# A change to a kernel

A Trainium2 kernel in Tile. Each change is traced through the code before it is run; then its result is given, and at the end why.

## The inputs

From the reference program:

~~~python
kernel_name = 'mk_flamingo_gated_d2_seqx_r4_040c79'
~~~

The reference program's inputs, by name, type and shape:

~~~text
x: float32 [2, 1024, 256]
ctx_768: float32 [2, 154, 192]
g_xattn: float32 [2]
g_ffn: float32 [2]
L0_xattn_Wq: float32 [256, 1024]
L0_xattn_Wk: float32 [192, 1024]
L0_xattn_Wv: float32 [192, 1024]
L0_xattn_Wo: float32 [1024, 256]
L0_xattn_bo: float32 [256]
L0_ffn_W1: float32 [8, 256, 1024]
L0_ffn_b1: float32 [8, 1024]
L0_ffn_W2: float32 [8, 512, 256]
L0_ffn_b2: float32 [8, 256]
L0_ffn_Wr: float32 [256, 8]
L0_ffn_br: float32 [8]
L1_xattn_Wq: float32 [256, 1024]
L1_xattn_Wk: float32 [192, 1024]
L1_xattn_Wv: float32 [192, 1024]
L1_xattn_Wout: float32 [1024, 256]
L1_xattn_bout: float32 [256]
L1_ffn_cn_w1: float32 [256, 256]
L1_ffn_cn_b1: float32 [256]
L1_ffn_cn_w2: float32 [256, 128]
L1_ffn_cn_b2: float32 [128]
L1_ffn_cn_w3: float32 [128, 64]
L1_ffn_cn_b3: float32 [64]
L1_ffn_cn_w4: float32 [64, 1]
L1_ffn_cn_b4: float32 [1]
L1_ffn_gc_w1: float32 [256, 128]
L1_ffn_gc_b1: float32 [128]
L1_ffn_gc_w2: float32 [128, 64]
L1_ffn_gc_b2: float32 [64]
L1_ffn_gc_w3: float32 [64, 1]
L1_ffn_gc_b3: float32 [1]
L1_ffn_adaptive_range: float32 [1]
~~~

## The kernel

This version passes the check below. Parts that the changes do not touch are left out, as marked.

~~~python
import math
from contextlib import ExitStack
import numpy as np
import concourse.bacc as _bacc
import concourse.bass as bass
import concourse.tile as _tile
from concourse import mybir
from concourse._compat import with_exitstack
from concourse.bass_utils import run_bass_kernel_spmd
F32 = mybir.dt.float32
F16 = mybir.dt.float16
I32 = mybir.dt.int32
U32 = mybir.dt.uint32
AF = mybir.ActivationFunctionType
ALU = mybir.AluOpType
AX = mybir.AxisListType
PSUM = bass.MemoryType.PSUM
DRAM = bass.MemoryType.DRAM
P = 128
D = 256
NTOK = 2048
NT = NTOK // P
NB = 2
KEYS = 308
UNITS = 8
UPAD = 320
NCH = UNITS * UPAD // P
EPS = 1e-5
NE = 8
HID = 512
MT = 2 * NTOK // P + NE - 1
FGAP = 3
QTR = UNITS // 2
SX = 16.0
SW = 64.0
SP = 4096.0
SU = 64.0
class Ordered:
    def __init__(self, tc, engine):
        self.tc, self.engine = tc, engine
    def __getattr__(self, name):
        f = getattr(self.engine, name)
        def call(*a, **k):
            ins = f(*a, **k)
            self.tc.keep_in_program_order(ins)
            return ins
        return call
class Engines:
    def __init__(self, tc):
        nc = tc.nc
        self.vector = Ordered(tc, nc.vector)
        self.scalar = Ordered(tc, nc.scalar)
        self.gpsimd = Ordered(tc, nc.gpsimd)
        self.tensor = Ordered(tc, nc.tensor)
        self.sync = nc.sync
class Plan:
    def __init__(self):
        self.slots, self.now, self.count = {}, -1, 0
    def at(self, slot, rank, f, *a):
        assert slot >= self.now
        self.slots.setdefault(slot, []).append((rank, self.count, f, a))
        self.count += 1
    def run(self):
        while self.slots:
            self.now += 1
            todo = self.slots.get(self.now, [])
            while todo:
                todo.sort(key=lambda e: e[:2])
                rank, _, f, a = todo.pop(0)
                f(*a)
            self.slots.pop(self.now, None)
class Kern:
    def __init__(self, ctx, tc, ins, out):
        self.ctx, self.tc, self.ins, self.out = ctx, tc, ins, out
        self.nc = self.pinned = Engines(tc)
    def free_order(self, on):
        self.nc = self.tc.nc if on else self.pinned
    def split_steps(self, hi, lo, src, scale, act=True):
        nc = self.nc
        def high():
            if act:
                nc.scalar.activation(hi, src, AF.Copy, scale=scale)
            else:
                nc.vector.tensor_scalar_mul(hi, src, scale)
        def low():
            nc.vector.scalar_tensor_tensor(lo, src, scale, hi, ALU.mult, ALU.subtract)
        return high, low
    def split(self, *a, **k):
        for f in self.split_steps(*a, **k):
            f()
    def mm3(self, ps, a, b, first=True, last=True):
        mm = self.nc.tensor.matmul
        mm(ps, a[0], b[0], start=first, stop=False)
        mm(ps, a[0], b[1], start=False, stop=False)
        mm(ps, a[1], b[0], start=False, stop=last)
    def consts(self):
        nc, tc, ins = self.nc, self.tc, self.ins
        cp = self.cp = self.ctx.enter_context(tc.tile_pool(name="const", bufs=1))
        self.nhalf = cp.tile([P, 1], F32, name="nhalf")
        nc.gpsimd.memset(self.nhalf, -0.5)
        g = cp.tile([P, 4], F32, name="gates")
        nc.sync.dma_start(g[:, 0:2], ins["g_xattn"].broadcast_to([P, 2]))
        nc.sync.dma_start(g[:, 2:4], ins["g_ffn"].broadcast_to([P, 2]))
        self.tg = cp.tile([P, 4], F32, name="tgates")
        nc.scalar.activation(self.tg, g, AF.Tanh)
        self.tgu = cp.tile([P, 2], F32, name="tgu")
        nc.vector.tensor_scalar_mul(self.tgu, self.tg[:, 0:2], SU / (SX * SW))
    def layernorm(self, pool, xt, hl):
        nc = self.nc
        st = pool.tile([P, 6], F32, name="ln_st")
        mv = pool.tile([P, 2], F32, name="ln_mv")
        rs = pool.tile([P, 1], F32, name="ln_rs")
        xn = pool.tile([P, D], F32, name="ln_xn")
        def moments():
            nc.vector.bn_stats(st, xt)
            nc.vector.bn_aggr(mv, st)
            nc.gpsimd.tensor_scalar(rs, mv[:, 1:2], EPS, 1.0 / (SX * SX), ALU.add, ALU.mult)
            nc.gpsimd.tensor_tensor(rs, rs, self.nhalf, ALU.pow)
        def scale():
            nc.vector.tensor_scalar(xn, xt, mv[:, 0:1], rs, ALU.subtract, ALU.mult)
        def high():
            nc.scalar.copy(hl[:, 0:D], xn)
        def low():
            nc.gpsimd.tensor_tensor(hl[:, D : 2 * D], xn, hl[:, 0:D], ALU.subtract)
        return moments, scale, high, low
    def load_ctx(self, wpool):
        nc, pool = self.nc, self.cp
        cT = self.ins["ctxT"]
        a = wpool.tile([P, KEYS], F32, name="ctx_a")
        b = wpool.tile([P, KEYS], F32, name="ctx_b")
        nc.sync.dma_start(a, cT[0:P])
        nc.sync.dma_start(b[0:64], cT[P:192])
        nc.sync.dma_start(b[64:128], cT[P:192])
        self.c1 = [pool.tile([P, KEYS], F16, name=f"c1_{i}") for i in range(2)]
        self.c2 = [pool.tile([P, KEYS], F16, name=f"c2_{i}") for i in range(2)]
        self.split(self.c1[0], self.c1[1], a, SX)
        self.split(self.c2[0], self.c2[1], b, SX)
    def ctx_weight(self, pool, w, pair):
        nc = self.nc
        s = slice(pair * D, (pair + 1) * D)
        a = pool.tile([P, D], F32, name="cw_a", bufs=2)
        b = pool.tile([P, D], F32, name="cw_b", bufs=2)
# ... lines 143 to 145 left out
        hi = pool.tile([P, D], F16, name="cw_hi", bufs=2)
        lo = pool.tile([P, D], F16, name="cw_lo", bufs=2)
        st = pool.tile([P, D], F16, name="cw_st", bufs=2)
        def convert():
            self.split(hi, lo, a, SW, act=False)
            nc.vector.tensor_scalar_mul(st, b, SW)
            nc.vector.scalar_tensor_tensor(st[64:128], b[64:128], SW, st[64:128], ALU.mult, ALU.subtract)
        return (hi, lo, st), convert
    def ctx_project(self, ps, w, i):
        mm = self.nc.tensor.matmul
        hi, lo, st = w
        s = slice(i * P, (i + 1) * P)
        o = ps[:, :KEYS]
        mm(o, hi[:, s], self.c1[0], start=True, stop=False)
        mm(o, hi[:, s], self.c1[1], start=False, stop=False)
        mm(o, lo[:, s], self.c1[0], start=False, stop=False)
        mm(o, st[:, s], self.c2[0], start=False, stop=False)
        mm(o, st[0:64, s], self.c2[1][0:64], start=False, stop=True)
    def place(self, dst, ps, u):
        sc = SX / (SX * SW)
        if len(dst) == 1:
            hi, lo = dst[0]
            self.split(hi[:, u, :KEYS], lo[:, u, :KEYS], ps[:, :KEYS], sc)
            return
        for b in range(2):
            hi, lo = dst[b]
            for h in range(2):
                r = slice(h * 64, h * 64 + 64)
                k = slice(h * 154, h * 154 + 154)
                self.split(hi[r, u, k], lo[r, u, k], ps[r, b * 154 : (b + 1) * 154], sc)
    def k_pair(self, layer, KT, pair, wpool, psp):
        w, convert = self.ctx_weight(wpool, self.ins[f"L{layer}_Wk"], pair)
        convert()
        for i in range(2):
            ps = psp.tile([P, 512], F32, name="ps_q")
            self.ctx_project(ps, w, i)
            self.place(KT, ps, 2 * pair + i)
    def v_pair(self, layer, VT, pair, wpool, psp):
        pool, name = psp
        pss = []
        w = {}
        def load():
            w["w"], convert = self.ctx_weight(wpool, self.ins[f"L{layer}_Wv"], pair)
            convert()
        def project():
            for i in range(2):
                ps = pool.tile([P, 512], F32, name=name)
                self.ctx_project(ps, w["w"], i)
                pss.append(ps)
        def evacuate():
            for i in range(2):
                self.place(VT, pss[i], i)
        return load, project, evacuate
    def wo_pair(self, layer, pair, wpool):
        nc = self.nc
        wo = wpool.tile([P, 2, D], F32, name="wo", bufs=2)
        nc.sync.dma_start(
            wo, self.ins[f"L{layer}_Wo"][pair * D : (pair + 1) * D].rearrange("(u p) d -> p u d", p=P)
        )
        wos = [wpool.tile([P, 2, D], F16, name=f"wo_{i}", bufs=2) for i in range(2)]
        self.split(wos[0], wos[1], wo, SW, act=False)
        return wos
    def u_pair(self, layer, U, VT, wos, pair, psp, name):
# ... lines 209 to 211 left out
        for cc, n in ((0, 2), (2, 1), (3, 2)):
            ps = psp.tile([P, 512], F32, name=name)
# ... lines 214 to 226 left out
    def load_wq(self, layer, pool, wpool):
        nc = self.nc
        ws = [pool.tile([P, 2, 1024], F16, name=f"wq_{i}") for i in range(2)]
        for c in range(4):
            s = slice(c * D, (c + 1) * D)
            w = wpool.tile([P, 2, D], F32, name="wq", bufs=2)
            nc.sync.dma_start(w, self.ins[f"L{layer}_Wq"][:, s].rearrange("(k p) d -> p k d", p=P))
            self.split(ws[0][:, :, s], ws[1][:, :, s], w, SW)
        return ws
    def attention(self, layer, KT, U, wq, bo, load_x, get_x, put_x, pools, extra=(), late=None):
        nc = self.nc
        nb = len(KT)
        G = 2 if layer == 0 else 1
# ... lines 240 to 243 left out
        Pb = [[pool.tile([P, UNITS, UPAD], F16, name=f"P{i}_{j}", bufs=1) for j in range(2)] for i in range(2)]
# ... lines 245 to 249 left out
        at = plan.at
        def prepare(t):
            blk, i = divmod(t, nblk)
            if i == 0:
                xTs[blk] = pool.tile([P, 4, nblk * P], F16, name="xT", bufs=2)
            xt = xs[t] = get_x(t)
            hl = xp.tile([P, 2 * D], F16, name="xhl")
            steps = self.layernorm(xp, xt, hl)
            def turn():
                steps[3]()
                nc.gpsimd.tensor_tensor(xt, xt, bo, ALU.add)
                nc.sync.dma_start(xTs[blk][:, :, i * P : (i + 1) * P], hl, transpose=True)
            return (*steps[:3], turn)
        def project(blk, up):
            if up == 0:
                qs[blk] = [pool.tile([P, UNITS, nblk * P], F16, name=f"q{i}", bufs=2) for i in range(2)]
            xT, q = xTs[blk], qs[blk]
            ps = psp.tile([P, 512], F32, name="ps_q")
            for j in range(2):
                u = 2 * up + j
                for k in range(2):
                    self.mm3(
                        ps[:, j * D : (j + 1) * D],
                        [w[:, k, u * P : (u + 1) * P] for w in wq],
                        [xT[:, k, :], xT[:, 2 + k, :]],
                        first=k == 0,
                        last=k == 1,
# ... lines 277 to 279 left out
        def scores(t, g):
# ... lines 281 to 283 left out
            if g == 0:
                Es[t] = (
                    pool.tile([P, UNITS, KEYS], F32, name="E", bufs=2),
                    pool.tile([P, UNITS * G], F32, name="nm", bufs=2),
                    pool.tile([P, UNITS * G], F32, name="sm", bufs=2),
                    pool.tile([P, UNITS * G], F32, name="rc", bufs=2),
                )
            pss_t[t, g] = ps = pss.tile([P, 2, 512], F32, name="ps_s")
# ... lines 292 to 294 left out
        def maxima(t, g):
            nm, ps = Es[t][1], pss_t[t, g]
            hs = slice(g * 2 * G, (g + 1) * 2 * G)
            nc.vector.tensor_reduce(
                nm[:, hs],
                ps[:, :, :KEYS].rearrange("p u (g k) -> p u g k", g=G),
                AX.X,
                ALU.max,
                negate=True,
            )
            nc.vector.tensor_scalar_mul(nm[:, hs], nm[:, hs], c)
        def exponent(t, g):
            E, nm, sm, rc = Es[t]
            ps = pss_t.pop((t, g))
            for j in range(2):
                for h in range(G):
                    i = (2 * g + j) * G + h
                    nc.scalar.activation(
                        E[:, 2 * g + j, h * keys : (h + 1) * keys],
                        ps[:, j, h * keys : (h + 1) * keys],
                        AF.Exp,
                        bias=nm[:, i : i + 1],
                        scale=c,
                        accum_out=sm[:, i : i + 1],
                    )
        def normalize(t, h):
            E, nm, sm, rc = Es[t]
            us = slice(4 * h, 4 * h + 4)
            hs = slice(4 * h * G, (4 * h + 4) * G)
            nc.vector.reciprocal(rc[:, hs], sm[:, hs])
            nc.vector.tensor_scalar_mul(rc[:, hs], rc[:, hs], SP)
            Ev = E[:, us, :].rearrange("p u (g k) -> p (u g) k", g=G)
            nc.gpsimd.tensor_tensor(Ev, Ev, rc[:, hs].unsqueeze(2).broadcast_to([P, 4 * G, keys]), ALU.mult)
        def high(t, h):
            us = slice(4 * h, 4 * h + 4)
            f = nc.vector.tensor_copy if h else nc.scalar.copy
            f(Pb[t % 2][0][:, us, :KEYS], Es[t][0][:, us, :])
        def low(t, h):
            E, Pt = Es[t][0], Pb[t % 2]
            us = slice(4 * h, 4 * h + 4)
            e = nc.gpsimd if h else nc.vector
            e.tensor_tensor(Pt[1][:, us, :KEYS], E[:, us, :], Pt[0][:, us, :KEYS], ALU.subtract)
        def turn_p(t, h):
            Pt = Pb[t % 2]
            if h == 0:
                PTs[t] = [late().tile([P, NCH, P], F16, name=f"PT{i}", bufs=2) for i in range(2)]
            us = slice(4 * h, 4 * h + 4)
            cs = slice(h * NCH // 2, (h + 1) * NCH // 2)
            for i in range(2):
                nc.sync.dma_start(
                    PTs[t][i][:, cs, :], Pt[i][:, us, :].rearrange("p u k -> p (u k)"), transpose=True
                )
        def weighted(t, g):
            b = t // (NT // NB) if nb == 2 else 0
            PT = PTs[t]
            if g == 0:
                pos[t] = pso.tile([P, 512], F32, name="ps_o")
            po = pos[t]
            for ch in range(5 * g, 5 * g + 5):
                self.mm3(
                    po[:, :D],
                    [a[:, ch, :] for a in PT],
                    [a[:, ch, :] for a in U[b]],
                    first=ch == 0,
                    last=ch == NCH - 1,
                )
            if g == 3:
                self.side = po[:, D:]
        front = 5
        def begin(t, slot):
            steps = prepare(t)
            steps[0]()
            at(slot + 2, 4, steps[1])
            at(slot + 3, 4, steps[2])
            at(slot + 4, 6, steps[3])
        def finish(t, slot):
            for d, rank, f in put_x(t, pos.pop(t)[:, :D], xs.pop(t)) or ():
                at(slot + d, rank, f)
        def start_q(blk, up, slot):
            hi, lo = project(blk, up)
            at(slot + 1, 4, hi)
            at(slot + 2, 4, lo)
        for t in range(NT):
            s = 4 * t
            for g in range(4):
                at(s + g, 1, scores, t, g)
                at(s + g, 5, maxima, t, g)
                at(s + g + 1, 0, exponent, t, g)
                at(s + 8 + g, 2, weighted, t, g)
            for h in range(2):
                e = s + 2 * h + 2
                at(e, 6, normalize, t, h)
                at(e + 2, 4, high, t, h)
                at(e + 3, 4, low, t, h)
                if late and e + 3 <= 7:
                    at(7, 11, turn_p, t, h)
                else:
                    at(e + 3, 7, turn_p, t, h)
            at(s + 12, 4, finish, t, s + 12)
            if t % nblk == 0 and t + nblk < NT:
                for up in range(4):
                    at(s + 2 * up + 1, 3, start_q, t // nblk + 1, up, s + 2 * up + 1)
            if t + front < NT:
                at(s, 7, begin, t + front, s)
            if t + front + 2 < NT:
                at(s, 6, load_x, t + front + 2)
        for t in range(min(front + 2, NT)):
            load_x(t)
        for t in range(4):
            for f in prepare(t):
                f()
        yield
        at(1, 7, begin, 4, 1)
        for up in range(QTR):
            for f in project(0, up):
                f()
        for slot, rank, f in extra:
            at(slot, rank, f)
        plan.run()
        yield
    def gated_bias(self, name, gate, pool):
        nc = self.nc
        b = pool.tile([P, D], F32, name=f"gb_{name}")
        nc.sync.dma_start(b, self.ins[name].broadcast_to([P, D]))
        nc.vector.tensor_scalar_mul(b, b, self.tg[:, gate : gate + 1])
        return b
    def layer0_attention(self, x_in, x_out, xsd, w1d, W2, right):
        nc, tc = self.nc, self.tc
        with ExitStack() as es:
            pool = lambda n, b=1, s=es, **k: s.enter_context(tc.tile_pool(name=n, bufs=b, **k))
            psp = pool("a0_psq", 2, space=PSUM)
            pss = pool("a0_pss", 2, space=PSUM)
            pso = pool("a0_pso", 2, space=PSUM)
            kb = ExitStack()
            k0 = pool("a0_kb0", s=kb, side="right")
            k1 = pool("a0_kb1")
            xp = pool("a0_x", 2)
            wk = pool("a0_work")
            tmp = ExitStack()
            wp = pool("a0_w", s=tmp)
            self.load_ctx(wp)
            KT = [[p.tile([P, UNITS, KEYS], F16, name=f"KT{b}_{i}") for i in range(2)] for b, p in enumerate((k0, k1))]
            U = [[p.tile([P, NCH, D], F16, name=f"U{b}_{i}") for i in range(2)] for b, p in enumerate((k0, k1))]
            VT = [
                [[wp.tile([P, 2, UPAD], F16, name=f"VT{r}{b}_{i}") for i in range(2)] for b in range(2)] for r in range(2)
            ]
            for hl in KT:
                for t in hl:
                    nc.gpsimd.memset(t, 0.0)
            xin = {}
            def load_x(t):
                xin[t] = xp.tile([P, D], F32, name="xin", bufs=12)
                nc.sync.dma_start(xin[t], x_in[t * P : (t + 1) * P, :])
            def put_x(t, ps, xb):
                xo = xp.tile([P, D], F32, name="xo")
                nc.vector.scalar_tensor_tensor(xo, ps, 1.0 / (SP * SU), xb, ALU.mult, ALU.add)
                nc.sync.dma_start(x_out[t * P : (t + 1) * P, :], xo)
                return self.route_tile(t, xp, pso, xo, xsd)
            extra = []
            wos = {}
            for p in range(QTR):
                load, project, evacuate = self.v_pair(0, VT[p % 2], p, wp, (pso, "ps_o"))
                def up(p=p):
                    for b in range(2):
                        self.u_pair(0, U[b], VT[p % 2][b], wos[p], p, pso, "ps_o")
                extra += [
                    (p, 4, load),
                    (p, 4, lambda p=p: wos.__setitem__(p, self.wo_pair(0, p, wp))),
                    (p + 1, 3, project),
                    (p + 1, 5, evacuate),
                    (p + 2, 3, up),
                ]
            extra.append((7, 9, tmp.close))
            st = {}
            def open_stage():
                st["p"] = pool("a0_stage")
                st["pt"] = pool("a0_pt")
            extra.append((7, 10, open_stage))
            def w1_steps(i):
                e, k, half = i // 4, i // 2 % 2, i % 2
                cols = slice(half * HID, (half + 1) * HID)
                T = {}
                def load():
                    T["w"] = st["p"].tile([P, HID], F32, name="raw", bufs=3)
                    nc.sync.dma_start(T["w"], self.ins["L0_W1"][e, k * P : (k + 1) * P, cols])
                    T["h"] = [st["p"].tile([P, HID], F16, name=f"w1_{j}", bufs=2) for j in range(2)]
                def store():
                    for j in range(2):
                        nc.sync.dma_start(w1d[j, e, k, :, cols], T["h"][j])
                low = lambda: self.split_steps(*T["h"], T["w"], SW)[1]()
                high = lambda: self.split_steps(*T["h"], T["w"], SW)[0]()
                return load, high, low, store
            for i in range(4 * NE):
                load, high, low, store = w1_steps(i)
                s = 8 + i
                extra += [(s, 8, load), (s + 2, 4, high), (s + 3, 4, low), (s + 3, 8, store)]
            def w2_steps(i):
                e, k = i // 2, slice(i % 2 * 2, i % 2 * 2 + 2)
                T = {}
                def load():
                    T["w"] = st["p"].tile([P, 2, D], F32, name="raw", bufs=3)
                    nc.sync.dma_start(
                        T["w"],
                        self.ins["L0_W2"][e, k.start * P : k.stop * P].rearrange("(k p) d -> p k d", p=P),
                    )
                low = lambda: self.split_steps(W2[0][:, e, k], W2[1][:, e, k], T["w"], SW)[1]()
                high = lambda: self.split_steps(W2[0][:, e, k], W2[1][:, e, k], T["w"], SW)[0]()
                return load, high, low
            def swap():
                kb.close()
                p = pool("w2", s=right, side="right", reuse_waits="tile")
                W2[:] = [p.tile([P, NE, HID // P, D], F16, name=f"W2_{i}") for i in range(2)]
            last = 4 * (NT // NB - 1) + 8 + 3
            extra.append((last, 9, swap))
            for i in range(2 * NE):
                load, high, low = w2_steps(i)
                s = last + 3 + i
                extra += [(s, 8, load), (s + 2, 4, high), (s + 3, 4, low)]
            bo = self.gated_bias("L0_bo", 0, k1)
            steps = self.attention(
                0, KT, U, (wq := []), bo, load_x, xin.pop, put_x, (wk, xp, psp, pss, pso), extra, lambda: st["pt"]
            )
            next(steps)
            for r in VT:
                for b in r:
                    for t in b:
                        nc.gpsimd.memset(t, 0.0)
            for p in range(QTR):
                self.k_pair(0, KT, p, wp, psp)
            wq += self.load_wq(0, k1, wp)
            next(steps)
    def context1(self, KT, VT, wpool, psp):
        nc = self.nc
        for t in VT:
            nc.gpsimd.memset(t[:, :, KEYS:], 0.0)
        for p in range(QTR):
            self.k_pair(1, [KT], p, wpool, psp)
        for p in range(QTR):
            for f in self.v_pair(1, [[t[:, 2 * p : 2 * p + 2] for t in VT]], p, wpool, (psp, "ps_q")):
                f()
    def layer1_attention(self, x1d, ysd, KT, VT, x3, o, sums):
        nc, tc = self.nc, self.tc
        with ExitStack() as es:
            pool = lambda n, b=1, s=es, **k: s.enter_context(tc.tile_pool(name=n, bufs=b, **k))
            psp = pool("a1_psq", 2, space=PSUM)
            pss = pool("a1_pss", 2, space=PSUM)
            pso = pool("a1_pso", 2, space=PSUM)
            kp = pool("a1_k")
            xp = pool("a1_x", 2)
            wk = pool("a1_work")
            bo = self.gated_bias("L1_bo", 1, kp)
            tmp = ExitStack()
            wp = pool("a1_w", s=tmp)
            st = {}
            def open_pt():
                tmp.close()
                st["pt"] = pool("a1_pt")
            xin = {}
            def load_x(t):
                x1 = xp.tile([P, D], F32, name="x1", bufs=7)
                nc.sync.dma_start(x1, x1d[t * P : (t + 1) * P, :])
                xin[t] = [x1]
                for k in range(2):
                    y = xp.tile([P, D], F32, name=f"yg{k}", bufs=7)
                    c = k * NT + t
                    nc.gpsimd.indirect_dma_start(
                        y, None, ysd, bass.IndirectOffsetOnAxis(self.slot[:, c : c + 1], 0)
                    )
                    xin[t].append(y)
            def get_x(t):
                x, *ys = xin.pop(t)
                for k, y in enumerate(ys):
                    xn = x3[:, t, :] if k else xp.tile([P, D], F32, name="xc")
                    nc.vector.scalar_tensor_tensor(xn, y, self.gate[:, k, t : t + 1], x, ALU.mult, ALU.add)
                    x = xn
                return x
            def put_x(t, ps, xb):
                nc.vector.scalar_tensor_tensor(x3[:, t, :], ps, 1.0 / (SP * SU), xb, ALU.mult, ALU.add)
                return self.ffn_tile(t, xp, pso, x3[:, t, :], o, sums)
            U = [kp.tile([P, NCH, D], F16, name=f"U1_{i}") for i in range(2)]
            wq = []
            steps = self.attention(
                1, [KT], [U], wq, bo, load_x, get_x, put_x, (wk, xp, psp, pss, pso), [(3, 0, open_pt)], lambda: st["pt"]
            )
            self.free_order(True)
            for p in range(QTR):
                wos = self.wo_pair(1, p, wp)
                self.u_pair(1, U, [t[:, 2 * p : 2 * p + 2] for t in VT], wos, p, pso, "ps_o")
            wq += self.load_wq(1, kp, wp)
            self.free_order(False)
            next(steps)
            next(steps)
    def moe_consts(self):
        nc, cp = self.nc, self.cp
        self.iota = cp.tile([P, P], F32, name="iota")
        nc.sync.dma_start(self.iota, self.ins["c_iota"])
        self.tok = cp.tile([P, NT], F32, name="tok")
        nc.sync.dma_start(self.tok, self.ins["c_tok"])
        self.tri = cp.tile([P, P], F16, name="tri")
        nc.sync.dma_start(self.tri, self.ins["c_tri"])
        self.tri8 = cp.tile([P, NE, NE], F32, name="tri8")
        nc.sync.dma_start(self.tri8, self.ins["c_tri8"])
        self.ones = cp.tile([P, P], F16, name="ones")
        nc.gpsimd.memset(self.ones, 1.0)
        self.br = cp.tile([P, NE], F32, name="br")
        nc.sync.dma_start(self.br, self.ins["L0_br"].broadcast_to([P, NE]))
        wr = cp.tile([P, 2, NE], F32, name="wr")
        nc.sync.dma_start(wr, self.ins["L0_Wr"].rearrange("(k p) e -> p k e", p=P))
        self.wr = [cp.tile([P, 2, NE], F16, name=f"wr{i}") for i in range(2)]
        self.split(self.wr[0], self.wr[1], wr, SW)
        self.logits = cp.tile([P, NT, NE], F32, name="logits")
        self.top = cp.tile([P, NT, NE], F32, name="top")
        self.topi = cp.tile([P, NT, NE], U32, name="topi")
    def side_ps(self, t, pso):
        return self.side if t + 2 < NT else pso.tile([P, 512], F32, name="ps_o")[:, D:]
    def route_tile(self, t, pool, pso, xt, xsd):
        nc = self.nc
        hl = pool.tile([P, 2 * D], F16, name="rhl")
        xT = pool.tile([P, 4, P], F16, name="rxT")
        steps = self.layernorm(pool, xt, hl)
        ps_l = {}
        def turn():
            steps[3]()
            nc.sync.dma_start(xsd[t * P : (t + 1) * P, :], hl)
            nc.sync.dma_start(xT, hl, transpose=True)
        def logits():
            ps = ps_l[0] = self.side_ps(t, pso)
            n = 0
            for k in range(2):
                for i in range(2):
                    for j in range(2):
                        nc.tensor.matmul(
                            ps[:, :NE], xT[:, 2 * i + k, :], self.wr[j][:, k, :], start=n == 0, stop=n == 7
                        )
                        n += 1
        def largest():
            ps = ps_l[0]
            lg = self.logits[:, t, :]
            nc.vector.scalar_tensor_tensor(lg, ps[:, :NE], 1.0 / (SX * SW), self.br, ALU.mult, ALU.add)
            nc.vector.max(self.top[:, t, :], lg)
            nc.vector.max_index(self.topi[:, t, :], self.top[:, t, :], lg)
        return tuple(zip((1, 3, 4, 5, 7, 8), (4, 4, 4, 6, 3, 4), (*steps[:3], turn, logits, largest)))
    def route(self, pool, psp):
        nc, cp = self.tc.nc, self.cp
        V = nc.vector
        st = lambda n, shape, dt=F32: pool.tile(shape, dt, name=n)
        idx = st("r_idx", [P, 2, NT])
        V.tensor_copy(idx, self.topi[:, :, 0:2].rearrange("p t k -> p k t"))
        iota8 = self.iota[:, :NE]
        oh = st("r_oh", [P, 2, NT, NE])
        for k in range(2):
            V.tensor_tensor(
                oh[:, k],
                idx[:, k, :].unsqueeze(2).broadcast_to([P, NT, NE]),
                iota8.unsqueeze(1).broadcast_to([P, NT, NE]),
                ALU.is_equal,
            )
        M = st("r_M", [P, NT * NE], F16)
        V.tensor_tensor(M, oh[:, 0].rearrange("p t e -> p (t e)"), oh[:, 1].rearrange("p t e -> p (t e)"), ALU.add)
        ps = psp.tile([P, 512], F32, name="ps_q")
        nc.tensor.matmul(ps[:, : NT * NE], self.tri, M, start=True, stop=False)
        for s in range(1, NT):
            nc.tensor.matmul(
                ps[:, s * NE : NT * NE], self.ones, M[:, : (NT - s) * NE], start=False, stop=s == NT - 1
            )
        pc = psp.tile([P, 512], F32, name="ps_q")
        for t in range(NT):
            nc.tensor.matmul(
                pc[:, :NE], self.ones, M[:, t * NE : (t + 1) * NE], start=t == 0, stop=t == NT - 1
            )
        cnt = st("r_cnt", [P, NE])
        V.tensor_copy(cnt, pc[:, :NE])
        cmp = st("r_cmp", [P, NE, NT])
        c128 = st("r_c128", [P, NT])
        V.tensor_scalar_mul(c128, self.iota[:, :NT], float(P))
        V.tensor_tensor(
            cmp,
            cnt.unsqueeze(2).broadcast_to([P, NE, NT]),
            c128.unsqueeze(1).broadcast_to([P, NE, NT]),
            ALU.is_gt,
        )
        tiles = st("r_tiles", [P, NE])
        V.tensor_reduce(tiles, cmp, AX.X, ALU.add)
        cum = st("r_cum", [P, NE, NE])
        V.tensor_tensor(cum, tiles.unsqueeze(1).broadcast_to([P, NE, NE]), self.tri8, ALU.mult)
        end = st("r_end", [P, NE])
        V.tensor_reduce(end, cum, AX.X, ALU.add)
        beg = st("r_beg", [P, NE])
        V.tensor_tensor(beg, end, tiles, ALU.subtract)
        ecmp = st("r_ecmp", [P, MT, NE])
        V.tensor_tensor(
            ecmp,
            end.unsqueeze(1).broadcast_to([P, MT, NE]),
            self.iota[:, :MT].unsqueeze(2).broadcast_to([P, MT, NE]),
            ALU.is_le,
        )
        ef = st("r_ef", [P, MT])
        V.tensor_reduce(ef, ecmp, AX.X, ALU.add)
        V.tensor_scalar_min(ef, ef, float(NE - 1))
        self.expert = cp.tile([P, MT], I32, name="expert")
        V.tensor_copy(self.expert, ef)
        pos = st("r_pos", [P, NT, NE])
        V.scalar_tensor_tensor(
            pos,
            beg.unsqueeze(1).broadcast_to([P, NT, NE]),
            float(P),
            ps[:, : NT * NE].rearrange("p (t e) -> p t e", e=NE),
            ALU.mult,
            ALU.add,
        )
        sel = st("r_sel", [P, 2, NT, NE])
        for k in range(2):
            V.tensor_tensor(sel[:, k], oh[:, k], pos, ALU.mult)
        slot = st("r_slot", [P, 2 * NT])
        V.tensor_reduce(slot, sel.rearrange("p k t e -> p (k t) e"), AX.X, ALU.add)
        self.slot = cp.tile([P, 2 * NT], I32, name="slot")
        V.tensor_copy(self.slot, slot)
        hi_i = st("r_hi_i", [P, 2 * NT], I32)
        V.tensor_single_scalar(hi_i, self.slot, 7, ALU.logical_shift_right)
        hi_f = st("r_hi_f", [P, 2 * NT])
        V.tensor_copy(hi_f, hi_i)
        lo_f = st("r_lo_f", [P, 2 * NT])
        V.scalar_tensor_tensor(lo_f, hi_f, -float(P), slot, ALU.mult, ALU.add)
        pi = psp.tile([P, 512], F32, name="ps_q")
        for c in range(2 * NT):
            row = pool.tile([P, P], F16, name="r_row", bufs=3)
            V.tensor_scalar(row, self.iota, lo_f[:, c : c + 1], None, ALU.is_equal)
            col = pool.tile([P, MT], F16, name="r_col", bufs=3)
            V.tensor_scalar(
                col,
                self.iota[:, :MT],
                hi_f[:, c : c + 1],
                self.tok[:, c % NT : c % NT + 1],
                ALU.is_equal,
                ALU.mult,
            )
            nc.tensor.matmul(pi[:, :MT], row, col, start=c == 0, stop=c == 2 * NT - 1)
        self.source = cp.tile([P, MT], I32, name="source")
        V.tensor_copy(self.source, pi[:, :MT])
        d = st("r_d", [P, NT])
        V.tensor_tensor(d, self.top[:, :, 1], self.top[:, :, 0], ALU.subtract)
        nc.scalar.activation(d, d, AF.Exp)
        s1 = st("r_s1", [P, NT])
        V.tensor_scalar_add(s1, d, 1.0)
        V.reciprocal(s1, s1)
        self.gate = cp.tile([P, 2, NT], F32, name="gate")
        g = self.tg[:, 2:3]
        V.tensor_scalar(self.gate[:, 0, :], s1, g, 1.0 / (SX * SW), ALU.mult, ALU.mult)
        V.tensor_tensor(self.gate[:, 1, :], self.gate[:, 0, :], d, ALU.mult)
    def load_biases(self, pool, wpool, psp):
        nc = self.nc
        sel = wpool.tile([NE, NE, P], F16, name="sel")
        nc.sync.dma_start(sel, self.ins["c_sel"])
        outs = []
        for n, width in (("b1", 2 * HID), ("b2", D)):
            raw = wpool.tile([NE, width], F32, name=f"{n}raw")
            nc.sync.dma_start(raw, self.ins[f"L0_{n}"])
            hl = [wpool.tile([NE, width], F16, name=f"{n}_{i}") for i in range(2)]
            self.split(hl[0], hl[1], raw, SW)
            b = pool.tile([P, NE, width], F32, name=n)
            flat = b.rearrange("p e h -> p (e h)")
            w = min(width, 512)
            for c in range(NE * width // 512):
                ps = psp.tile([P, 512], F32, name="ps_q")
                for i in range(512 // w):
                    e, s = divmod(c * 512 + i * w, width)
                    for j in range(2):
                        nc.tensor.matmul(
                            ps[:, i * w : (i + 1) * w], sel[:, e, :], hl[j][:, s : s + w], start=j == 0, stop=j == 1
                        )
                nc.scalar.activation(flat[:, c * 512 : (c + 1) * 512], ps, AF.Copy, scale=SX)
            outs.append(b)
        return outs
    def experts(self, pool, psh, psy, weights, xsd, ysd):
        nc = self.nc
        W1, W2, b1, b2 = weights
        ET = mybir.EngineType
        why = "the expert index is clamped to 0..7 when it is made"
        def row(w, e, *rest):
            return w[(slice(None), bass.ds(e, 1), *rest)].rearrange("p o f -> p (o f)")
        live = {}
        def fetch(j):
            xg = pool.tile([P, 2 * D], F16, name="xg", bufs=3)
            nc.gpsimd.indirect_dma_start(
                xg, None, xsd, bass.IndirectOffsetOnAxis(self.source[:, j : j + 1], 0)
            )
            live[j] = {"xg": xg}
        def turn(j):
            L = live[j]
            L["xT"] = pool.tile([P, 4, P], F16, name="xgT", bufs=3)
            nc.sync.dma_start(L["xT"], L["xg"], transpose=True)
        def hidden(j):
            L = live[j]
            e = L["e"] = self.tc.nc.values_load(
                self.expert[0:1, j : j + 1],
                engines=[ET.PE, ET.DVE],
                min_val=0,
                max_val=NE - 1,
                skip_runtime_bounds_check_because=why,
            )
            xT = L["xT"]
            for half in range(2):
                ps = L[half] = psh.tile([P, HID], F32, name=f"ps_h{half}")
                s = slice(half * HID, (half + 1) * HID)
                for k in range(2):
                    self.mm3(
                        ps,
                        [xT[:, k, :], xT[:, 2 + k, :]],
                        [row(w, e, k, s) for w in W1],
                        first=k == 0,
                        last=k == 1,
                    )
        def gate(j):
            L = live[j]
            a = pool.tile([P, HID], F32, name="m_a", bufs=2)
            nc.vector.tensor_tensor(a, L[0], row(b1, L["e"], slice(0, HID)), ALU.add)
            sl = pool.tile([P, HID], F32, name="m_s", bufs=2)
            nc.scalar.activation(sl, a, AF.Silu, scale=1.0 / (SX * SW))
            g = L["g"] = pool.tile([P, HID], F32, name="m_g", bufs=2)
            nc.vector.tensor_tensor(g, L[1], row(b1, L["e"], slice(HID, 2 * HID)), ALU.add)
            nc.gpsimd.tensor_tensor(g, g, sl, ALU.mult)
        def high(j):
            L = live[j]
            hl = L["hl"] = pool.tile([P, 2, HID], F16, name="m_hl", bufs=2)
            nc.scalar.activation(hl[:, 0], L["g"], AF.Copy, scale=SX / (SX * SW))
        def low(j):
            L = live[j]
            hl = L["hl"]
            nc.vector.scalar_tensor_tensor(hl[:, 1], L["g"], SX / (SX * SW), hl[:, 0], ALU.mult, ALU.subtract)
            L["aT"] = pool.tile([P, 8, P], F16, name="m_aT", bufs=2)
            nc.sync.dma_start(L["aT"], hl.rearrange("p i h -> p (i h)"), transpose=True)
        def output(j):
            L = live[j]
            ps = L["y"] = psy.tile([P, 512], F32, name="ps_y")
            for k in range(4):
                self.mm3(
                    ps[:, :D],
                    [L["aT"][:, k, :], L["aT"][:, 4 + k, :]],
                    [row(w, L["e"], k, slice(0, D)) for w in W2],
                    first=k == 0,
                    last=k == 3,
                )
        def store(j):
            L = live.pop(j)
            y = pool.tile([P, D], F32, name="m_y", bufs=3)
            nc.vector.tensor_tensor(y, L["y"][:, :D], row(b2, L["e"], slice(0, D)), ALU.add)
            nc.sync.dma_start(ysd[j * P : (j + 1) * P, :], y)
        steps = (
            (turn, 2),
            (high, -2),
            (gate, -1),
            (fetch, 3),
            (low, -2),
            (store, -4),
            (hidden, 0),
            (output, -3),
# ... lines 851 to 855 left out
    def ffn_consts(self, pool, wpool):
        nc, ins = self.tc.nc, self.ins
        self.cn = {}
        w = wpool.tile([P, 2, 256], F32, name="cnr_w1")
        nc.sync.dma_start(w, ins["cn_w1"].rearrange("(k p) m -> p k m", p=P))
        self.cn["w1"] = [pool.tile([P, 2, 256], F16, name=f"cn_w1_{i}") for i in range(2)]
        self.split(*self.cn["w1"], w, SW)
        for n, kt, m in (("w2", 2, 128), ("w3", 1, 64)):
            self.cn[n] = pool.tile([P, kt, m], F32, name=f"cn_{n}")
            nc.sync.dma_start(self.cn[n], ins[f"cn_{n}"].rearrange("(k p) m -> p k m", p=P))
        w = wpool.tile([64, 1], F32, name="cnr_w4")
        nc.sync.dma_start(w, ins["cn_w4"])
        self.cn["w4"] = pool.tile([64, P], F32, name="cn_w4")
        nc.vector.tensor_copy(self.cn["w4"], w.broadcast_to([64, P]))
        self.gc = {}
        for n, kt, m in (("w1", 2, 128), ("w2", 1, 64)):
            self.gc[n] = pool.tile([P, kt, m], F32, name=f"gc_{n}")
            nc.sync.dma_start(self.gc[n], ins[f"gc_{n}"].rearrange("(k p) m -> p k m", p=P))
        w = wpool.tile([64, 1], F32, name="gcr_w3")
        nc.sync.dma_start(w, ins["gc_w3"])
        self.gc["w3"] = pool.tile([64, P], F32, name="gc_w3")
        nc.vector.tensor_copy(self.gc["w3"], w.broadcast_to([64, P]))
        for d, pre, cols in ((self.cn, "cn", (("b1", 2), ("b2", 1), ("b3", 0))), (self.gc, "gc", (("b1", 1), ("b2", 0)))):
            for n, k in cols:
                r = P if k else 64
                d[n] = pool.tile([r, max(k, 1)], F32, name=f"{pre}_{n}")
                nc.sync.dma_start(d[n], ins[f"{pre}_{n}"].rearrange("(k p) o -> p (k o)", p=r))
        for d, n, src in ((self.cn, "b4", "cn_b4"), (self.gc, "b3", "gc_b3")):
            d[n] = pool.tile([P, 1], F32, name=src)
            nc.sync.dma_start(d[n], ins[src].broadcast_to([P, 1]))
            nc.vector.tensor_scalar_mul(d[n], d[n], 0.5)
        self.sgn = pool.tile([P, 1], F32, name="sgn")
        nc.sync.dma_start(self.sgn, ins["c_sgn"])
        ar = pool.tile([P, 1], F32, name="ar")
        nc.sync.dma_start(ar, ins["adaptive_range"].broadcast_to([P, 1]))
        self.sar = pool.tile([P, 1], F32, name="sar")
        nc.vector.tensor_tensor(self.sar, ar, self.sgn, ALU.mult)
        self.slope = pool.tile([P, 1], F32, name="slope")
        nc.vector.tensor_scalar_mul(self.slope, self.sar, 0.3)
        self.ident = pool.tile([P, P], F32, name="ident")
        nc.sync.dma_start(self.ident, ins["c_ident"])
    def global_net(self, pool, psp, sums, A):
        nc, gc = self.nc, self.gc
        tile = lambda n, c=1: pool.tile([P, c], F32, name=n)
        m, h1, h2, th = tile("gc_m", 2), tile("gc_h1"), tile("gc_h2"), tile("gc_th")
        def mean():
            nc.vector.tensor_reduce(m, sums, AX.X, ALU.add)
            nc.vector.tensor_scalar_mul(m, m, 2.0 / (NTOK * SX))
        def first():
            ps = psp.tile([P, 512], F32, name="ps_f")
            for k in range(2):
                nc.tensor.matmul(ps[:, :1], gc["w1"][:, k, :], m[:, k : k + 1], start=k == 0, stop=k == 1)
            nc.scalar.activation(h1, ps[:, :1], AF.Gelu, bias=gc["b1"])
        def second():
            ps = psp.tile([P, 512], F32, name="ps_f")
            nc.tensor.matmul(ps[:64, :1], gc["w2"][:, 0, :], h1, start=True, stop=True)
            nc.scalar.activation(h2[:64], ps[:64, :1], AF.Gelu, bias=gc["b2"])
        def third():
            ps = psp.tile([P, 512], F32, name="ps_f")
            nc.tensor.matmul(ps[:, :1], gc["w3"], h2[:64], start=True, stop=True)
            nc.scalar.activation(th, ps[:, :1], AF.Tanh, bias=gc["b3"], scale=0.5)
        def finish():
            nc.vector.tensor_scalar_mul(th, th, 0.7)
            nc.vector.tensor_tensor(A, th, self.sar, ALU.mult)
            nc.vector.scalar_tensor_tensor(A, self.sgn, 0.1, A, ALU.mult, ALU.add)
        return mean, first, second, third, finish
    def ffn_tile(self, t, pool, pso, xt, o, sums):
        nc = self.nc
        st = pool.tile([P, 6], F32, name="f_st")
        mv = pool.tile([P, 2], F32, name="f_mv")
        rs = pool.tile([P, 1], F32, name="f_rs")
        xn = pool.tile([P, D], F32, name="f_xn")
        ps_t = {}
        def moments():
            nc.vector.bn_stats(st, xt)
            nc.vector.bn_aggr(mv, st)
            nc.gpsimd.tensor_scalar(rs, mv[:, 1:2], EPS, 1.0 / (SX * SX), ALU.add, ALU.mult)
            nc.gpsimd.tensor_tensor(rs, rs, self.nhalf, ALU.pow)
        def scale():
            nc.vector.tensor_scalar(xn, xt, mv[:, 0:1], rs, ALU.subtract, ALU.mult)
        def turn():
            ps = ps_t[0] = self.side_ps(t, pso)
            for k in range(2):
                nc.tensor.transpose(ps[:, k * P : (k + 1) * P], xn[:, k * P : (k + 1) * P], self.ident)
        def keep():
            blk, i = divmod(t, 4)
            for k in range(2):
                nc.scalar.activation(
                    o[blk][k][:, i * P : (i + 1) * P],
                    ps_t[0][:, k * P : (k + 1) * P],
                    AF.Copy,
                    accum_out=sums[:, k, t : t + 1],
                )
        return (1, 4, moments), (3, 4, scale), (7, 3, turn), (8, 4, keep)
    def ffn_cycle(self, pool, psp, o, A):
# ... lines 951 to 953 left out
        tile16 = lambda n: pool.tile([P, 512], F16, name=n)
        tile32 = lambda n, **k: pool.tile([P, 512], F32, name=n, **k)
        V = nc.vector
        def o_high():
            s["o"] = [(tile16(f"f_oh{k}"), tile16(f"f_ol{k}")) for k in range(2)]
            nc.scalar.copy(s["o"][0][0], o[0])
            V.tensor_copy(s["o"][1][0], o[1])
        def o_low():
            for k in range(2):
                V.tensor_tensor(s["o"][k][1], o[k], s["o"][k][0], ALU.subtract)
        def l1():
            s["p1"] = []
            for m in range(2):
                ps = psp.tile([P, 512], F32, name="ps_f")
                for k, xk in enumerate(s["o"]):
                    self.mm3(
                        ps, [t[:, k, m * P : (m + 1) * P] for t in cn["w1"]], xk, first=k == 0, last=k == 1
                    )
                s["p1"].append(ps)
        def g1():
            s["h1"] = [tile32(f"f_a{m}") for m in range(2)]
            for m in range(2):
                nc.scalar.activation(s["h1"][m], s["p1"][m], AF.Gelu, bias=cn["b1"][:, m : m + 1], scale=sc)
        def l2():
            ps = s["p2"] = psp.tile([P, 512], F32, name="ps_f")
            for k in range(2):
                nc.tensor.matmul(ps, cn["w2"][:, k, :], s["h1"][k], start=k == 0, stop=k == 1)
        def g2():
            s["h2"] = tile32("f_b")
            nc.scalar.activation(s["h2"], s["p2"], AF.Gelu, bias=cn["b2"])
        def l3():
            ps = s["p3"] = psp.tile([P, 512], F32, name="ps_f")
            nc.tensor.matmul(ps[:64], cn["w3"][:, 0, :], s["h2"], start=True, stop=True)
        def g3():
            s["h3"] = tile32("f_c")
            nc.scalar.activation(s["h3"][:64], s["p3"][:64], AF.Gelu, bias=cn["b3"])
        def l4():
            ps = s["p4"] = psp.tile([P, 512], F32, name="ps_f")
            nc.tensor.matmul(ps, cn["w4"], s["h3"][:64], start=True, stop=True)
        def g4():
            s["th"] = tile32("f_th")
            nc.scalar.activation(s["th"], s["p4"], AF.Tanh, bias=cn["b4"], scale=0.5)
        def c0():
            s["cs"] = tile32("f_cs")
            V.tensor_scalar(s["cs"], s["th"], self.slope, A(), ALU.mult, ALU.add)
            s["d"] = [tile32(f"f_d{k}") for k in range(2)]
            for k in range(2):
                nc.gpsimd.tensor_tensor(s["d"][k], s["cs"], o[1 - k], ALU.mult)
        def c1():
            new = [tile32(f"f_o{k}", bufs=5) for k in range(2)]
            for k in range(2):
                V.tensor_tensor(new[k], o[k], s["d"][k], ALU.subtract if k else ALU.add)
            o[:] = new
        return o_high, o_low, l1, g1, l2, g2, l3, g3, l4, g4, c0, c1
    def ffn(self, pool, psp, o, sums, x3, out):
        nc = self.nc
        NBK = NTOK // 512
        A = {}
        gsteps = {}
        for b in range(NB):
            A[b] = pool.tile([P, 1], F32, name=f"gc_A{b}", bufs=1)
            gsteps[b] = self.global_net(pool, psp, sums[:, :, 8 * b : 8 * b + 8], A[b])
        g = pool.tile([P, 1], F32, name="f_g")
        nc.vector.tensor_scalar_mul(g, self.tg[:, 3:4], 1.0 / SX)
        def final(b, i):
            def f():
                ps = psp.tile([P, 512], F32, name="ps_f")
                for k in range(2):
                    nc.tensor.transpose(ps[:, k * P : (k + 1) * P], o[b][k][:, i * P : (i + 1) * P], self.ident)
                t = 4 * b + i
                y = pool.tile([P, D], F32, name="f_y", bufs=4)
                nc.vector.scalar_tensor_tensor(y, ps[:, :D], g, x3[:, t, :], ALU.mult, ALU.add)
                nc.sync.dma_start(out[t * P : (t + 1) * P, :], y)
            return f
# ... lines 1028 to 1035 left out
        live = {}
# ... lines 1037 to 1049 left out
def kernel_body(ctx, tc, ins, out):
# ... lines 1051 to 1053 left out
    dp = ctx.enter_context(tc.tile_pool(name="dram", bufs=1, space=DRAM))
    x1d = dp.tile([NTOK, D], F32, name="x1d")
    xsd = dp.tile([NTOK, 2 * D], F16, name="xsd")
    ysd = dp.tile([MT * P, D], F32, name="ysd")
    w1d = dp.tile([2, NE, 2, P, 2 * HID], F16, name="w1d")
    W2 = []
    right = ExitStack()
    k.layer0_attention(ins["x"], x1d, xsd, w1d, W2, right)
    k1p = ctx.enter_context(tc.tile_pool(name="k1", bufs=1, reuse_waits="tile"))
    KT = [k1p.tile([P, UNITS, KEYS], F16, name=f"KT1_{i}") for i in range(2)]
    VT = [k1p.tile([P, UNITS, UPAD], F16, name=f"VT1_{i}") for i in range(2)]
    with ExitStack() as es:
        pool = lambda n, b=1, s=es, **a: s.enter_context(tc.tile_pool(name=n, bufs=b, **a))
        wpool = pool("moe_w", reuse_waits="tile")
        W1 = [wpool.tile([P, NE, 2, 2 * HID], F16, name=f"W1_{i}") for i in range(2)]
        with ExitStack() as es2:
# ... lines 1070 to 1072 left out
            psg = pool("psg", 4, s=es2, space=PSUM)
            k.free_order(True)
            k.route(rp, psr)
            for i in range(2):
                for e in range(0, NE, 2):
                    tc.nc.sync.dma_start(
                        W1[i][:, e : e + 2].rearrange("p e k h -> p (e k) h"),
                        w1d[i, e : e + 2].rearrange("e k p h -> p (e k) h"),
                    )
            b1, b2 = k.load_biases(wpool, gp, psg)
# ... lines 1083 to 1088 left out
    x3 = k.cp.tile([P, NT, D], F32, name="x3")
    sums = k.cp.tile([P, 2, NT], F32, name="f_sums")
    with ExitStack() as es:
        pool = lambda n, b=1, **a: es.enter_context(tc.tile_pool(name=n, bufs=b, **a))
        cpool = pool("ffn_c")
        with tc.tile_pool(name="ffn_raw", bufs=1) as wp:
            k.ffn_consts(cpool, wp)
        o = [[cpool.tile([P, 512], F32, name=f"f_o{b}_{i}") for i in range(2)] for b in range(4)]
# ... lines 1097 to 1099 left out
def const_inputs():
    p = np.arange(P)
    return {
        "c_iota": np.tile(p.astype(np.float32), (P, 1)),
        "c_ident": np.eye(P, dtype=np.float32),
        "c_sgn": np.where(p < 64, 1.0, -1.0).astype(np.float32)[:, None],
        "c_tok": (p[:, None] + P * np.arange(NT)[None, :]).astype(np.float32),
        "c_sel": np.ascontiguousarray(np.broadcast_to(np.eye(NE, dtype=np.float16)[:, :, None], (NE, NE, P))),
        "c_tri": (p[:, None] < p[None, :]).astype(np.float16),
        "c_tri8": np.tile((np.arange(NE)[None, :] <= np.arange(NE)[:, None]).astype(np.float32), (P, 1, 1)),
    }
def kernel(x, ctx_768, g_xattn, g_ffn, **w):
# ... lines 1112 to 1137 left out
    ins = {
        n: nc.dram_tensor(f"in_{n}_dram", v.shape, mybir.dt.from_np(v.dtype), kind="ExternalInput").ap()
        for n, v in arrays.items()
    }
    out = nc.dram_tensor("out_0_dram", (NTOK, D), F32, kind="ExternalOutput").ap()
# ... lines 1143 to 1148 left out
~~~

## The check

Each version is built for the chip and then run in the instruction-level simulator with its race detector on. The run must end, and the outputs must be finite and agree with the reference within bounds. A version can fail by a data race, a semaphore race, a deadlock, NaN or inf, wrong values, a read of memory that it has not written, or a refusal by the build. The simulator fills memory that was never written with NaN and refuses most reads of bytes that still belong to an earlier tile. Tile gives a tile its slot at its first write; tiles of one tag take their slots in the order in which the code first writes them, while other ready work may be reordered; a deadlock over slots is found when the kernel is built.

## Change 1, to the kernel above

~~~diff
--- before.py
+++ after.py
@@ -476,24 +476,24 @@
                 T = {}
                 def load():
                     T["w"] = st["p"].tile([P, HID], F32, name="raw", bufs=3)
-                    nc.sync.dma_start(T["w"], self.ins["L0_W1"][e, k * P : (k + 1) * P, cols])
+                    nc.scalar.dma_start(T["w"], self.ins["L0_W1"][e, k * P : (k + 1) * P, cols])
                     T["h"] = [st["p"].tile([P, HID], F16, name=f"w1_{j}", bufs=2) for j in range(2)]
                 def store():
                     for j in range(2):
-                        nc.sync.dma_start(w1d[j, e, k, :, cols], T["h"][j])
+                        nc.scalar.dma_start(w1d[j, e, k, :, cols], T["h"][j])
                 low = lambda: self.split_steps(*T["h"], T["w"], SW)[1]()
                 high = lambda: self.split_steps(*T["h"], T["w"], SW)[0]()
                 return load, high, low, store
             for i in range(4 * NE):
                 load, high, low, store = w1_steps(i)
                 s = 8 + i
-                extra += [(s, 8, load), (s + 2, 4, high), (s + 3, 4, low), (s + 3, 8, store)]
+                extra += [(s, 8, load), (s + 2, 4, high), (s + 3, 4, low), (s + 4, 3, store)]
             def w2_steps(i):
                 e, k = i // 2, slice(i % 2 * 2, i % 2 * 2 + 2)
                 T = {}
                 def load():
                     T["w"] = st["p"].tile([P, 2, D], F32, name="raw", bufs=3)
-                    nc.sync.dma_start(
+                    nc.scalar.dma_start(
                         T["w"],
                         self.ins["L0_W2"][e, k.start * P : k.stop * P].rearrange("(k p) d -> p k d", p=P),
                     )
@@ -615,8 +615,8 @@
         ps_l = {}
         def turn():
             steps[3]()
+            nc.sync.dma_start(xT, hl, transpose=True)
             nc.sync.dma_start(xsd[t * P : (t + 1) * P, :], hl)
-            nc.sync.dma_start(xT, hl, transpose=True)
         def logits():
             ps = ps_l[0] = self.side_ps(t, pso)
             n = 0
~~~

### Trace

1. The hunks in order.
   - `w1_steps.load`: the DMA into `raw` (3 slots, [P, 512] F32) moves from `nc.sync` to `nc.scalar`.
   - `w1_steps.store`: the two DMAs from `w1_0`, `w1_1` (2 slots each, [P, 512] F16) into `w1d` move to `nc.scalar`.
   - The store entry moves from (s+3, rank 8) to (s+4, rank 3).
   - `w2_steps.load`: the DMA into `raw` ([P, 2, 256] F32, 2 KiB a partition as before) moves to `nc.scalar`.
   - `route_tile.turn`: the transpose `xT <- hl` now precedes the store `xsd <- hl`.

2. What does `nc.scalar` mean here? Layer 0 runs with `self.nc = self.pinned`, an `Engines`. There `self.scalar = Ordered(tc, nc.scalar)`, while `self.sync = nc.sync` is bare. So each moved DMA passes through `Ordered.__getattr__`, which calls `self.tc.keep_in_program_order(ins)`. The DMAs are pinned among the ACT instructions in program order. `nc.gpsimd.indirect_dma_start` already passes through the same wrapper, so a DMA instruction is an accepted argument to it.

3. Legality: the Trainium skill's DMA page lists DMAs issued from ACT as HWDGE, and HWDGE may not cast or accumulate. `raw` F32 from an F32 input and `w1d` F16 from F16 `w1_j`: no cast. The W2 load is F32 to F32. No transpose moved to ACT; transposes stay on sync, so no second transposing stream appears.

4. Tag `w1_j`, 2 slots: does the later store cause a slot cycle? The tile takes its slot at first write, which is `high` for w1_0 (ACT, slot s+2) and `low` for w1_1 (DVE, s+3). For i=0, s=8: high at 10 rank 4, low at 11 rank 4, store at 12 rank 3. For i=1: high 11, low 12, store 13. For i=2: high at 12 rank 4, reusing the w1_0 slot of i=0. Its releaser, store(0), is at 12 rank 3, before high(2) at rank 4. So on the pinned ACT queue store(0) precedes high(2). With the store at rank 5 or later, high(2) would have waited for an instruction behind it; rank 3 avoids that.

5. w1_1: low(2) at slot 13 rank 4 needs store(0) of slot 12. It comes earlier. Middle trip i=16, s=24: store(14) at 22+4=26 rank 3, high(16) at 26 rank 4. The last trip i=31, s=39: store at 43.

6. Tag `raw`, 3 slots: load(i) at 8+i rank 8 writes the slot of i-3, whose last reader is low(i-3) at (8+i-3)+3 = 8+i rank 4. Load(3) at 11 rank 8, low(0) at 11 rank 4: the reader is written earlier. Load on ACT waits for DVE low(0). Can DVE low(0) wait on ACT work behind load(3)? Low(0) needs high(0) at slot 10 rank 4 on ACT, earlier. DVE instructions ahead of low(0) in program order depend only on code written earlier. No backward edge.

7. Load-to-W2 transition: `last` = 4*7+11 = 39, W2 load i=0 at 42 rank 8, high at 44, low at 45. The last W1 load is 39, its low 42 rank 4. Loads 37, 38, 39 hold the three slots; load at 42 takes that of load 39-2=37, low at 40. Fine. At i=15 the load is slot 57, low 60, and the plan runs to slot 72+. Stage pool `st["p"]` stays open to the end of `es`.

8. Is store(i) reading finished data? Store reads T["h"][0] from high (ACT, slot s+2) and T["h"][1] from low (DVE, s+3 rank 4), both written earlier than s+4. Tile adds semaphore waits. `w1d` is read later by `tc.nc.sync.dma_start(W1[i]...)`; it is DRAM tile data from pool `dp`, so the read-after-write is tracked across queues.

9. Pool swap at slot 39: `kb.close()` and the W2 pool are on the right, independent of `raw`. `tmp.close` at (7, 9) precedes `open_stage` at (7, 10), and the first load is slot 8. The DMA into `raw` over a_0 work space needs waits on the earlier tiles' accesses. Those accesses are all written by slot 7, so for them an ACT-issued load waits only on earlier code.

10. Does stalling ACT endanger anything else? A blocked ACT load holds later exponents; every access it waits for over its data or its slot is earlier in code. Sync is not pinned, yet its DMAs that ACT waits for depend only on earlier writes. First-write order per tag is unchanged in kind.

11. `turn` swap: both DMAs read `hl`, writing different targets, `xT` and `xsd`. `steps[3]()` writes the low half of `hl` before either. `rhl` slot release waits for both. `logits` two slots later reads `xT` after its semaphore. `xsd` is read by `experts` via `xsd` gather, partly left out, but all 16 rows tiles are still stored.

12. Semaphores: the Trainium skill warns that two in-flight DMAs sharing one semaphore can satisfy a wait early. Here Tile assigns them, and no manual count exists in the diff. `sync` loses load, `scalar` gains it; the data waits of these DMAs follow their accesses, not the queue.

13. Forecast: no fault follows. The riskiest access is high(2) writing the w1_0 slot still read by store(0), now on the same pinned queue; `(s + 4, 3, store)` against `(s + 2, 4, high)` places the store first and closes it. The version should pass.

Verdict before the run: it passes the check (chance of passing: 88 in 100).

### Result

The version passed the check.

## Why change 1 passed

A near version deadlocked:

~~~text
DeadlockException: Deadlock detected!
Tile xin_2080 (needed by I-2081, InstDMACopy from kernel.py::447) is waiting for a slot of tag 'xin' (without tag= or offset=, a tile's tag is its name) of pool 'a0_x' (bufs=12); all of that tag's slots are held by xin_1159, xin_1370, xin_1597, xin_164, xin_166, xin_168, xin_170, xin_172, xin_174, xin_1839, xin_513, xin_960.
Tile w1_0_1267 (needed by I-1363, InstActivation from kernel.py::44) is waiting for a slot of tag 'w1_0' (without tag= or offset=, a tile's tag is its name) of pool 'a0_stage' (bufs=2); all of that tag's slots are held by w1_0_1175, w1_0_1228.
[cut]
~~~

From that version to this one:

~~~diff
--- before.py
+++ after.py
@@ -488,5 +488,5 @@
                 load, high, low, store = w1_steps(i)
                 s = 8 + i
-                extra += [(s, 8, load), (s + 2, 4, high), (s + 3, 4, low), (s + 4, 8, store)]
+                extra += [(s, 8, load), (s + 2, 4, high), (s + 3, 4, low), (s + 4, 3, store)]
             def w2_steps(i):
                 e, k = i // 2, slice(i % 2 * 2, i % 2 * 2 + 2)
~~~

The place most likely to break is the two-slot tag `w1_0`, now that `store` runs on `nc.scalar`. In layer 0 `nc.scalar` is `Ordered`, so each store is kept in ACT program order beside the `high` activations.

Tile `w1_0` of i=2 takes the slot of i=0, which store(0) releases. With `(s + 4, 3, store)`, store(0) is issued at slot 12 rank 3 and high(2) at slot 12 rank 4. The release therefore precedes the write that needs it. The same holds for every i and i+2, since both land on slot 12+i.

The near version had `(s + 4, 8, store)`. There high(2) is ahead of store(0) on the same in-order queue, and it waits for a slot that only the store behind it can free. The message matches: `w1_0_1267`, needed by an `InstActivation`, waits while `w1_0_1175` and `w1_0_1228` hold both slots. That these are the third tile and the first two is likely, not stated. The full `xin` tag is likely a consequence of the stalled ACT queue.

Before the change the store stood at `(s + 3, 8)`, which for i=0 is slot 11 and so already ahead of high(2) in slot 12, and it ran on `nc.sync`, which `Engines` leaves unwrapped. The rule comes from the code (`Ordered`, the ranks, `bufs=2`), confirmed by the message.

On a chip. No chip run of this version is shown, and a pass in the simulator leaves that open.

The trace in hindsight. The forecast was right. Step 4 decided it: slot 12 rank 3 against slot 12 rank 4, with the prediction that rank 5 or later would wait, which the near version's rank 8 confirms. One clause of step 2 rests on left-out lines: that `nc.gpsimd.indirect_dma_start` "already passes through the same wrapper" depends on whether `free_order` is off when `experts` and `layer1_attention` take `self.nc`, and that is not printed. The pass settles that a wrapped ACT DMA builds, and that the `raw` rotation of step 6 and the reordered `turn` of step 11 hold in the simulator.

To carry over. When a DMA that frees a pool slot moves to an engine kept in program order, check that it is issued before that engine's next write needing the slot, down to the rank within one plan slot.
